# A change to a kernel

A Trainium2 kernel in raw Bass. Each change is traced through the code before it is run; then its result is given, and at the end why.

## The inputs

From the reference program:

~~~python
kernel_name = 'mk_conv_preact_d1_conv_nchw256_r2_ec796a'
_drawn_inputs = setup_inputs
def setup_inputs(seed: int=0):
    np.random.seed(seed)
    _w = jnp.asarray
    def _rec_inputs():
        import jax
        import jax.numpy as jnp
        _gk = jax.random.key(seed)
        x = -0.0002928 + 1 * jax.random.normal(jax.random.fold_in(_gk, 1), (4, 128, 32, 32), jnp.float32)
        return x
    x = _rec_inputs()
    def _L0_conv_setup():
        import jax, jax.numpy as jnp
        import numpy as np
        THRESHOLD = 10.0
        K = 24
        EPS = 1e-09
        BN_EPS = 1e-05
        key = jax.random.key(seed)
        k0, k1, k2, k3 = jax.random.split(key, 4)
        B, C, H, W = (4, 128, 32, 32)
        x = jax.random.normal(k0, (B, C, H, W), jnp.float32)
        fc_w = jax.random.normal(k1, (C, C), jnp.float32) * (1.0 / np.sqrt(C))
        fc_b = jax.random.normal(k2, (C,), jnp.float32) * 0.01
        dist_w = jax.random.normal(k3, (32, C), jnp.float32) * (1.0 / np.sqrt(C))
        bn_gamma = jnp.ones((C,), jnp.float32)
        bn_beta = jnp.zeros((C,), jnp.float32)
        return {'x': x, 'fc_w': fc_w, 'fc_b': fc_b, 'dist_w': dist_w, 'bn_gamma': bn_gamma, 'bn_beta': bn_beta}
    _L0_conv_all = _L0_conv_setup()
    _L0_conv_in = {k: v for k, v in _L0_conv_all.items() if k in ('fc_w', 'fc_b', 'dist_w', 'bn_gamma', 'bn_beta')}
    del _L0_conv_all
    return {'x': x, 'L0_conv_fc_w': _L0_conv_in['fc_w'], 'L0_conv_fc_b': _L0_conv_in['fc_b'], 'L0_conv_dist_w': _L0_conv_in['dist_w'], 'L0_conv_bn_gamma': _L0_conv_in['bn_gamma'], 'L0_conv_bn_beta': _L0_conv_in['bn_beta']}
def setup_inputs(seed=0):
    import zlib
    import numpy as np
    out = dict(_drawn_inputs(seed))
    spreads = {'L0_conv_bn_gamma': (1.0, 0.2), 'L0_conv_bn_beta': (0.0, 0.1)}
    factors = {}
    for name, (base, spread) in spreads.items():
        noise = np.random.default_rng([zlib.crc32(name.encode()), seed]).standard_normal(out[name].shape)
        drawn = base * np.exp(spread * noise) if base else spread * noise
        out[name] = jnp.asarray(drawn.astype(out[name].dtype))
    for name, factor in factors.items():
        out[name] = (out[name] * factor).astype(out[name].dtype)
    return out
~~~

## The kernel

This version passes the check below. Parts that the changes do not touch are left out, as marked.

~~~python
from contextlib import ExitStack
import concourse.bass as bass
from concourse import mybir
from concourse.alu_op_type import AluOpType as ALU
import numpy as np
ACT = mybir.ActivationFunctionType
AX = mybir.AxisListType
F32 = mybir.dt.float32
BF16 = mybir.dt.bfloat16
I32 = mybir.dt.int32
P = 128
B, C, N, E = 4, 128, 1024, 32
TILES = N // P
ALL = B * TILES
HALF = N // 2
TH = TILES // 2
PIECES = 3
NEAREST = 24
CHUNK = 64
CHUNKS = N // CHUNK
GROUP = 4
GN_EPS, BN_EPS, DEG_EPS = 1e-5, 1e-5, 1e-9
assert GN_EPS == BN_EPS
KEYS = 8
HS = TILES
SIGNS = 3
# ... lines 27 to 41 stand in the diff
SELF_MOST = 49.0
# ... lines 43 to 55 stand in the diff
    return c
def halves():
    return [(h, slice(h * HALF, (h + 1) * HALF)) for h in range(2)]
def build(nc, x, fc_wT, fc_b, dist_wide, gamma, beta, const, norm_rows, inv_rows, out):
    ctx = ExitStack()
    with ctx:
        def sb(name, shape, dt=F32):
            return ctx.enter_context(nc.sbuf_tensor(name, shape, dt))
# ... lines 64 to 67 left out
        x_sb = sb("x_sb", [P, B, N])
        xn = sb("xn", [P, B, N])
        y = xn
        cst = sb("cst", [P, C_END])
# ... lines 72 to 74 left out
        bias = sb("bias", [P, 1])
        ident_b = sb("ident_b", [P, P], BF16)
        gn_stats = sb("gn_stats", [P, B, 2, 6])
        gn_mv = sb("gn_mv", [P, B, 2])
        gn_dm = sb("gn_dm", [P, B])
        gn_q = sb("gn_q", [P, B])
        gn_nm = sb("gn_nm", [P, B])
        gn_sd = sb("gn_sd", [P, B])
# ... lines 83 to 88 stand in the diff
        nsq = sb("nsq", [P, B, TILES])
        vast = sb("vast", [P, TILES])
        noise = sb("noise", [P, B, TILES])
        x32 = sb("x32", [P, N])
        xr32 = sb("xr32", [P, N])
        xp = sb("xp", [P, 2, TILES, PIECES * C + 1], BF16)
        key = sb("key", [P, KEYS, N])
        cand = sb("cand", [P, 2, CHUNKS, 8])
# ... lines 97 to 102 stand in the diff
        H = sb("H", [P, HS, N], BF16)
        HT = sb("HT", [P, 2, TILES, N], BF16)
        cs = sb("cs", [P, B, TILES])
        picked = sb("picked", [P, 1])
        rdv = sb("rdv", [P, B, TILES])
        rde = sb("rde", [P, TILES])
        t32 = sb("t32", [P, N])
        tr32 = sb("tr32", [P, N])
# ... lines 111 to 117 stand in the diff
        pg = ps("pg", [P, 2, HALF])
        pt = ps("pt", [P, T_BANKS, HALF])
        po = ps("po", [P, 2, HALF])
# ... lines 121 to 138 stand in the diff
            if k < ALL:
# ... lines 140 to 156 stand in the diff
            sp.dma_start(cst[:, :], const).then_inc(s["const_in"], 16)
            sp.wait_ge(s["x_in0"], 32)
            sp.dma_start(x_sb[:, 1, :], x[1]).then_inc(s["x_in1"], 16)
            sp.dma_start(x_sb[:, 2:B, :], x[2:B].rearrange("b c n -> c b n")).then_inc(s["x_in23"], 16)
            def norms_out(b):
                sp.wait_ge(s["r_made"], 2 * (b + 1))
                sp.dma_start(norm_rows[b:b + 1, :], right[E:E + 1, b % 2, :]).then_inc(s["norm_out"], 16)
            def norms_in(b):
                sp.wait_ge(s["norm_out"], 16 * (b + 1))
                sp.dma_start(nsq[:, b, :], norm_rows[b, :].rearrange("(t p) -> p t", p=P),
                             allow_slow_non_contiguous=True).then_inc(s["norm_in"], 16)
            def inverse_out(b):
                sp.wait_ge(s["rdv_ready"], b + 1)
                sp.dma_start(inv_rows[b, :].rearrange("(t p) -> p t", p=P), rdv[:, b, :],
                             allow_slow_non_contiguous=True).then_inc(s["rdv_out"], 16)
            def inverse_in(b):
                if b > 1:
                    sp.wait_ge(s["o_used"], 2 * (b - 1))
                sp.wait_ge(s["rdv_out"], 16 * (b + 1))
                sp.dma_start(dvb[:, b % 2, :], inv_rows[b:b + 1, :].to_broadcast([P, N])).then_inc(s["dvb_in"], 16)
            def transpose(b, t):
                k = b * TILES + t
                if t == 0 and b > 1:
                    sp.wait_ge(s["o_ready"], 2 * (b - 1))
                sp.wait_ge(s["h_ready"], k + 1)
# ... lines 182 to 187 left out
            for b in range(B):
                for t in range(TILES):
                    transpose(b, t)
                    if b > 0 and t == 0:
                        inverse_in(b - 1)
                    if t == EMB_STEP - 1 and b + 2 < B:
# ... lines 194 to 210 stand in the diff
            group = cst[:, C_GROUP:C_GROUP + P]
# ... lines 212 to 221 stand in the diff
            def embed(b):
                p = pair["emb", b, 0]
                if b == 0:
                    pe.wait_ge(s["d_in"], 16)
                else:
                    pe.wait_ge(s["xn_ready"], b)
                for h, cols in halves():
                    if b == 0:
                        pe.wait_ge(s["xn0_ready"], h + 1)
                    bank_free(p, h)
                    pe.matmul(pg[:, h, :], dW[:, :], xn[:, b, cols], start=True, stop=False,
# ... lines 233 to 240 stand in the diff
                if b == 0:
                    pe.wait_ge(s["w_in"], 16 * 4)
                for h, _ in halves():
                    bank_free(p, h)
                    for i in range(TH):
                        n = h * HALF + i * P
                        mm = pe.matmul(pg[:, h, i * C:(i + 1) * C], xn[:, b, n:n + P], wT[:, :], start=True, stop=True,
                                       skip_group_check=True)
                    mm.then_inc(s["filled"], 1)
            def fill_key(b, t):
                p = pair["key", b, t]
                for h, cols in halves():
# ... lines 253 to 255 left out
                    if t == TH and h == 0:
                        pe.wait_ge(s["l_made"], 2 * b + 2)
                    bank_free(p, h)
                    rows = slice(h * SECOND, h * SECOND + ROWS)
# ... lines 260 to 270 stand in the diff
                    pe.wait_ge(s["x_lo"], 2 * (b + 1))
                    if b == 0:
                        pe.wait_ge(s["ones_cols"], 1)
                    if b > 0:
                        pe.wait_ge(s["t_scaled"], 2 * b)
                pe.wait_ge(s["h_ready"], k + 1)
                for j in range(TILES):
                    lhs = H[:, k % HS, j * P:(j + 1) * P]
                    at = j % T_BLOCKS * (C + 1)
                    for q in range(PIECES):
                        wide = C + 1 if q == 0 else C
                        mm = pe.matmul(pt[:, j // T_BLOCKS, at:at + wide], lhs, x_cols(b, t, q, wide),
                                       start=(t == 0 and j % T_BLOCKS == 0 and q == 0),
                                       stop=(t == TILES - 1 and q == PIECES - 1), skip_group_check=True)
# ... lines 285 to 323 stand in the diff
                    for kind, bb, tt in pairs_of_step(b, t):
                        if kind == "key":
                            fill_key(bb, tt)
                        if kind == "x":
# ... lines 328 to 333 stand in the diff
                        gather(*GATHER[b, t])
                    if t == EMB_STEP and b + 2 < B:
# ... lines 336 to 346 stand in the diff
            act.dma_start(dW[:, :], dist_wide).then_inc(s["d_in"], 16)
            act.dma_start(wT[:, :], fc_wT).then_inc(s["w_in"], 16)
            act.dma_start(bias[:, :], fc_b).then_inc(s["w_in"], 16)
            act.dma_start(gb[:, 0:1], gamma).then_inc(s["w_in"], 16)
            act.dma_start(gb[:, 1:2], beta).then_inc(s["w_in"], 16)
            act.wait_ge(s["setup"], 1)
# ... lines 353 to 359 stand in the diff
                    act.wait_ge(s["filled"], 2 * p + h + 1)
                    act.activation(esq[:, cols], pg[:, h, :], ACT.Square).then_inc(s["e_sq"], 1)
            def operands(b):
                for h, cols in halves():
                    act.wait_ge(s["n_filled"], 2 * b + h + 1)
                    if b > 1:
                        act.wait_ge(s["norm_out"], 16 * (b - 1))
                    act.activation(left[:, b % 2, cols], pg[:, h, :], ACT.Identity, scale=cst[:, C_LR:C_LR + 1],
                                   bias=cst[:, C_LR + 1:C_LR + 2]).then_inc(s["l_made"], 1)
                    if b > 0:
                        act.activation(right[:, b % 2, cols], pg[:, h, :], ACT.Identity, scale=cst[:, C_LR + 2:C_LR + 3],
                                       bias=cst[:, C_LR + 3:C_LR + 4]).then_inc(s["r_made"], 1)
                for h in range(2):
                    act.wait_ge(s["l_made"], 2 * b + h + 1)
                    act.wait_ge(s["r_made"], 2 * b + h + 1)
                    act.sem_inc(s["drained"], 1)
# ... lines 376 to 388 left out
            def x_middle(b):
                for h in range(2):
                    act.wait_ge(s["x_res"], 2 * b + h + 1)
                    act.activation(x_cols(b, slice(h * TH, (h + 1) * TH), 1),
                                   xr32[:, h * HALF:(h + 1) * HALF].rearrange("p (t c) -> p t c", c=C),
                                   ACT.Copy).then_inc(s["x_mid"], 1)
            def drain_key(b, t):
                p = pair["key", b, t]
                k = b * TILES + t
                for h, cols in halves():
                    act.wait_ge(s["filled"], 2 * p + h + 1)
                    if h == 0 and k >= KEYS:
                        act.wait_ge(s["key_used"], k - KEYS + 1)
                    act.activation(key[:, k % KEYS, cols], pg[:, h, :], ACT.Copy).then_inc(s["drained"], 1)
            def mark(k):
                b, t = divmod(k, TILES)
                act.wait_ge(s["limited"], k + 1)
                if k >= SIGNS:
                    act.wait_ge(s["clipped"], k - SIGNS + 1)
                act.activation(sign[:, k % SIGNS, :], key[:, k % KEYS, :], ACT.Sign, scale=-KEY_SCALE,
                               bias=thr[:, k % THRS:k % THRS + 1], accum_out=cs[:, b, t:t + 1]).then_inc(s["signed"], 1)
            def t_high(b):
                for h, cols in halves():
                    act.wait_ge(s["t_scaled"], 2 * b + h + 1)
                    if h == 0 and b > 1:
                        act.wait_ge(s["o_ready"], 2 * (b - 1))
                    act.activation(tp[:, b % 2, 0, cols], t32[:, cols], ACT.Copy).then_inc(s["t_hi"], 1)
            def t_middle(b):
# ... lines 417 to 438 stand in the diff
                        if kind == "key":
                            drain_key(bb, tt)
                        if kind == "x":
                            drain_x(bb)
                        if kind == "emb":
                            squares(bb)
# ... lines 445 to 469 stand in the diff
            def x_tiles(a, h):
                return a[:, h * HALF:(h + 1) * HALF].rearrange("p (t c) -> p t c", c=C)
            def x_piece(b, h, q):
                return x_cols(b, slice(h * TH, (h + 1) * TH), q)
# ... lines 474 to 478 left out
            def x_low(b):
                for h in range(2):
                    pool.wait_ge(s["x_mid"], 2 * b + h + 1)
                    pool.tensor_tensor(x_piece(b, h, 2), x_tiles(xr32, h), x_piece(b, h, 1), ALU.subtract)\
                        .then_inc(s["x_lo"], 1)
            def t_residual(b):
                for h, cols in halves():
                    pool.wait_ge(s["t_hi"], 2 * b + h + 1)
                    pool.tensor_tensor(tr32[:, cols], t32[:, cols], tp[:, b % 2, 0, cols], ALU.subtract)\
                        .then_inc(s["t_res"], 1)
            def t_low(b):
                for h, cols in halves():
                    pool.wait_ge(s["t_mid"], 2 * b + h + 1)
                    pool.tensor_tensor(tp[:, b % 2, 2, cols], tr32[:, cols], tp[:, b % 2, 1, cols], ALU.subtract)\
                        .then_inc(s["t_lo"], 1)
            def residual(b, h):
                pool.wait_ge(s["o_used"], 2 * b + h + 1)
# ... lines 496 to 502 stand in the diff
                pool.tensor_scalar(H[:, k % HS, :], sign[:, k % SIGNS, :], -1.0, -0.5, ALU.add, ALU.mult)\
                    .then_inc(s["clipped"], 1)
            pool.wait_ge(s["gscale"], 2)
# ... lines 506 to 538 stand in the diff
            def signal(ins):
                chain[0] += 1
                ins.then_inc(s["step"], 1)
                return chain[0]
            def link(ins):
                dve.wait_ge(s["step"], signal(ins))
            def group_stats(a, z):
                for b in range(a, z):
                    for h in range(2):
                        ins = dve.bn_stats(gn_stats[:, b, h, :], x_sb[:, b, h * HALF:(h + 1) * HALF])
                return signal(ins)
            def group_moments(a, z):
                for b in range(a, z):
                    ins = dve.bn_aggr(gn_mv[:, b, :], gn_stats[:, b, :, :])
# ... lines 553 to 560 stand in the diff
                dve.wait_ge(s["gsd"], k + 1)
                dve.reciprocal(gn_rs[:, a:z], gn_sd[:, a:z]).then_inc(s["gscale"], 1)
            def self_noise(b):
                dve.wait_ge(s["norm_in"], 16 * (b + 1))
                link(dve.tensor_scalar(vast[:, :], nsq[:, b, :], -SELF_MOST / SELF_NOISE, LOWEST, ALU.is_lt, ALU.mult))
                link(dve.scalar_tensor_tensor(noise[:, b, :], nsq[:, b, :], SELF_NOISE, vast[:, :], ALU.mult, ALU.add))
                link(dve.tensor_scalar(noise[:, b, :], noise[:, b, :], HIGHEST, None, ALU.min))
            def candidates(k, chunks):
                if 0 in chunks:
                    dve.wait_ge(s["drained"], 2 * pair["key", k // TILES, k % TILES] + 2)
                for c in chunks:
                    ins = dve.max(cand[:, k % 2, c, :], key[:, k % KEYS, c * CHUNK:(c + 1) * CHUNK])
                if CHUNKS - 1 in chunks:
                    signal(ins)
            def limit(k):
# ... lines 576 to 580 left out
                dve.wait_ge(s["step"], chain[0])
                for r in range(3):
                    found = signal(dve.max(top[:, r, :], src))
                    ahead(4 * r, 4 * r + 2)
                    dve.wait_ge(s["step"], found)
                    if r < 2:
                        dst = cwork[:, r, :]
                        replaced = signal(dve.match_replace(dst, top[:, r, :], src, 2 * FIRST_OUT))
# ... lines 589 to 594 stand in the diff
                    read_flag(k - LAG)
# ... lines 596 to 603 stand in the diff
                under = dve.value_load(least[0:1, k % THRS:k % THRS + 1].bitcast(I32))
                with dve.If(under < UNDER_BITS):
# ... lines 606 to 608 left out
                dve.sem_inc(s["h_ready"], 1)
                dve.sem_inc(s["key_used"], 1)
            def pick(k):
# ... lines 612 to 614 left out
                def then(ins):
                    steps[0] += 1
                    ins.then_inc(s["slow_step"], 1)
                    dve.wait_ge(s["slow_step"], steps[0])
# ... lines 619 to 629 left out
                dve.sem_clear(s["slow_step"])
            def scale_t(b):
# ... lines 632 to 635 left out
                for js, banks, n in ((slice(0, full * T_BLOCKS), slice(0, full), T_BLOCKS),
                                     (slice(full * T_BLOCKS, TILES), slice(full, T_BANKS), TILES - full * T_BLOCKS)):
                    cols = pt[:, banks, C:n * (C + 1):C + 1]
                    ins = dve.tensor_scalar(rde[:, js].rearrange("p (a n) -> p a n", n=n), cols, DEG_EPS, None, ALU.max)
                link(ins)
                link(dve.reciprocal(rde[:, :], rde[:, :]))
                for h, groups in enumerate(T_GROUPS):
                    for j, n in groups:
                        blocks = pt[:, j // T_BLOCKS, j % T_BLOCKS * (C + 1):(j % T_BLOCKS + n) * (C + 1)]
                        ins = dve.tensor_tensor(t32[:, j * C:(j + n) * C].rearrange("p (j c) -> p j c", c=C),
                                                blocks.rearrange("p (j c) -> p j c", c=C + 1)[:, :, 0:C],
                                                rde[:, j:j + n].unsqueeze(2).to_broadcast([P, n, C]), ALU.mult)
                    ins.then_inc(s["t_scaled"], 1)
            def split_last_t(b):
                for h, cols in halves():
                    dve.wait_ge(s["t_hi"], 2 * b + h + 1)
                    dve.tensor_tensor(tr32[:, cols], t32[:, cols], tp[:, b % 2, 0, cols], ALU.subtract)\
                        .then_inc(s["t_res"], 1)
                for h, cols in halves():
                    dve.wait_ge(s["t_mid"], 2 * b + h + 1)
                    dve.tensor_tensor(tp[:, b % 2, 2, cols], tr32[:, cols], tp[:, b % 2, 1, cols], ALU.subtract)\
                        .then_inc(s["t_lo"], 1)
            def invert_dv(b):
# ... lines 659 to 672 stand in the diff
            dve.memset(xp[:, :, :, C:C + 1], 1.0).then_inc(s["ones_cols"], 1)
            dve.wait_ge(s["x_in0"], 32)
            dve.wait_ge(s["step"], group_stats(0, 1))
            group_moments(0, 1)
            group_scale(0, 0, 1)
            group_inverse(0, 0, 1)
            dve.wait_ge(s["gscale"], 1)
            for h, cols in halves():
# ... lines 681 to 699 stand in the diff
                    if k == TILES - 2:
                        self_noise(1)
# ... lines 702 to 734 stand in the diff
            dve.wait_ge(s["stats_done"], 1)
            link(dve.tensor_tensor(centre[:, 0:1], bn_mv[:, 0:1], bias[:, :], ALU.add))
            dve.tensor_tensor(centre[:, 1:2], bias[:, :], centre[:, 0:1], ALU.subtract)
            dve.wait_ge(s["bn_sd"], 1)
            link(dve.reciprocal(bn_s[:, 1:2], bn_s[:, 0:1]))
# ... lines 740 to 751 stand in the diff
    dist_wide = np.zeros((C, P), np.float32)
    dist_wide[:, 0:E] = np.transpose(L0_conv_dist_w)
    dist_wide[:, SECOND:SECOND + E] = np.transpose(L0_conv_dist_w)
    arrays = {
        "x": np.ascontiguousarray(x).reshape(B, C, N),
# ... lines 757 to 772 left out
~~~

## The check

Each version is built for the chip and then run in the instruction-level simulator with its race detector on. The run must end, and the outputs must be finite and agree with the reference within bounds. A version can fail by a data race, a semaphore race, a deadlock, NaN or inf, wrong values, a read of memory that it has not written, or a refusal by the build. The simulator fills memory that was never written with NaN and refuses most reads of bytes that still belong to an earlier tile.

## Change 1, to the kernel above

~~~diff
--- before.py
+++ after.py
@@ -27,15 +27,15 @@
 THRS = 4
 LAG = 2
 AHEAD = 5
-X_STEP, EMB_STEP = 3, 5
+X_STEP, EMB_STEP, EMB_FIRST = 3, 6, 1
 T_BLOCKS = HALF // (C + 1)
 T_BANKS = -(-TILES // T_BLOCKS)
-POOL_SUMS = (1, 2)
 ROWS = E + 2
 SECOND = P // 2
 LAST_IN = -float(np.nextafter(np.float32(100), np.float32(200))) / 2
 FIRST_OUT = -float(np.nextafter(np.float32(-2 * LAST_IN), np.float32(200))) / 2
-UNDER = N - 2 * NEAREST - 0.5
+FULL = N - 2 * NEAREST
+UNDER = P * FULL - 0.5
 UNDER_BITS = int(np.float32(UNDER).view(np.int32))
 KEY_SCALE = float(np.nextafter(np.float32(1), np.float32(0)))
 SELF_NOISE = 2.0 ** -11
@@ -43,13 +43,16 @@
 LOWEST = -3.0e38
 HIGHEST = -1.0e-20
 C_GROUP, C_IDENT, C_SQ, C_LR = 0, P, 2 * P, 3 * P
-C_END = C_LR + 4
+C_ONE = C_LR + 4
+C_END = C_ONE + 1
 def constants():
     c = np.zeros((P, C_END), np.float32)
     c[:, C_GROUP:C_GROUP + P] = np.kron(np.eye(P // GROUP), np.full((GROUP, GROUP), 1.0 / GROUP))
     c[:, C_IDENT:C_IDENT + P] = np.eye(P)
+    c[:, C_ONE] = 1.0
     for row in (0, SECOND):
-        c[row:row + E, C_SQ + row + E:C_SQ + row + E + 2] = -0.5
+        for copy in (0, SECOND):
+            c[row:row + E, C_SQ + copy + E:C_SQ + copy + E + 2] = -0.5
         c[row:row + E, C_LR] = c[row:row + E, C_LR + 2] = 1.0
         c[row + E, C_LR + 1] = c[row + E + 1, C_LR] = 1.0
         c[row + E, C_LR + 2] = c[row + E + 1, C_LR + 3] = 1.0
@@ -83,6 +86,7 @@
         gn_rs = sb("gn_rs", [P, B])
         eps_col = sb("eps_col", [P, 1])
         warm = sb("warm", [P, 1])
+        filler = sb("filler", [P, HALF], BF16)
         esq = sb("esq", [P, N])
         left = sb("left", [P, 2, N])
         right = sb("right", [P, 2, N])
@@ -97,6 +101,7 @@
         cwork = sb("cwork", [P, 2, CHUNKS * 8])
         top = sb("top", [P, 3, 8])
         thr = sb("thr", [P, THRS])
+        low = sb("low", [P, THRS])
         least = sb("least", [P, THRS])
         work = sb("work", [P, N])
         sign = sb("sign", [P, SIGNS, N], BF16)
@@ -111,7 +116,7 @@
         tp = sb("tp", [P, 2, PIECES, N], BF16)
         dvb = sb("dvb", [P, 2, N])
         prod = sb("prod", [P, 2, HALF])
-        bn_st = sb("bn_st", [P, B * 2, 6])
+        bn_st = sb("bn_st", [P, B * 2 + 1, 6])
         bn_mv = sb("bn_mv", [P, 2])
         centre = sb("centre", [P, 2])
         bn_s = sb("bn_s", [P, 4])
@@ -121,18 +126,19 @@
         misc = ps("misc", [P, HALF])
         names = ("const_in d_in w_in x_in0 x_in1 x_in23 out_done setup ones_cols gstat gmean gdm gvar gsd gscale "
                  "xn0_ready xn_ready filled drained e_sq n_filled l_made r_made norm_out norm_in x_hi x_res x_mid "
-                 "x_lo limited signed flagged flag_read clipped key_used h_ready h_used t_scaled t_hi t_res "
-                 "t_mid t_lo rdv_ready rdv_out dvb_in o_ready o_used y_ready step slow_step stats_done bn_sd "
-                 "bn_affine silu_done sum_dve sum_pool").split()
+                 "x_lo limited signed lowered flagged flag_read clipped key_used h_ready h_used t_scaled t_hi t_res "
+                 "t_mid t_lo rdv_ready rdv_out dvb_in spread dvb_made o_ready o_used y_ready step slow_step stats_done bn_sd "
+                 "bn_affine silu_done summed filler_set").split()
         s = {n: sem("s_" + n) for n in names}
         ht_in = [sem(f"s_ht_in{t}") for t in range(TILES)]
         def x_cols(b, t, q, wide=C):
             at = q * C + (q > 0)
             return xp[:, b % 2, t, at:at + wide]
         T_GROUPS = [[(0, 3), (3, 1)], [(4, 2), (6, 2)]]
+        g_sums = [misc, misc, po[:, 0, :]]
         block = ctx.enter_context(nc.Block())
         first_pairs = [("emb", 0, 0), ("key", 0, 0), ("key", 0, 1), ("x", 0, 0), ("key", 0, 2), ("key", 0, 3),
-                       ("emb", 1, 0), ("key", 0, 4)]
+                       ("key", 0, 4)]
         def pairs_of_step(b, t):
             got = []
             k = b * TILES + t + AHEAD
@@ -140,17 +146,29 @@
                 got.append(("key", k // TILES, k % TILES))
             if t == X_STEP and b + 1 < B:
                 got.append(("x", b + 1, 0))
+            if b == 0 and t == EMB_FIRST:
+                got.append(("emb", 1, 0))
             if t == EMB_STEP and b + 2 < B:
                 got.append(("emb", b + 2, 0))
             return got
         pair = {f: p for p, f in enumerate(first_pairs + [f for b in range(B) for t in range(TILES)
                                                            for f in pairs_of_step(b, t)])}
-        GATHER = {(b, t): (g, n) for b in range(B) for t in range(TILES) for g, n in
-                  ([(b - 1, 12)] if b == B - 1 and t >= 4 else
-                   [(b - 1, 8)] if b > 0 and t >= 4 else
-                   [(b - 2, 8)] if b > 1 and t < 2 else [])}
-        def silus_before(b, h):
-            return [1, 2, 3, 3, 4, 4, 5, 6][2 * b + h]
+        GATHER = {}
+        for b in range(1, B):
+            for t in range(3, TILES):
+                GATHER[b, t] = (b - 1, 10 if b == B - 1 and t > 3 else 8)
+            if b + 1 < B:
+                GATHER[b + 1, 0] = (b - 1, 8)
+        def parts(b):
+            return [(0, HALF), (HALF, 3 * HALF // 2), (3 * HALF // 2, N)] if b == B - 1 else [(0, HALF), (HALF, N)]
+        def out_bank(b, i):
+            a, z = parts(b)[i]
+            return ([pg[:, 0, :], pg[:, 1, :], misc] if b == B - 1 else [po[:, 0, :], po[:, 1, :]])[i][:, 0:z - a]
+        SILUS = [(b, a, z) for b in range(B) for a, z in ([(0, HALF), (HALF, N)] if b == 0 else
+                                                          parts(b) if b == B - 1 else [(0, N)])]
+        SUMS = [(b, a, z) for b in range(B) for a, z in parts(b)]
+        def silus_before(b, z):
+            return 1 + [sb == b and sa < z <= sz for sb, sa, sz in SILUS].index(True)
         @block.sync
         def _(sp):
             sp.dma_start(x_sb[:, 0, 0:HALF], x[0, :, 0:HALF]).then_inc(s["x_in0"], 16)
@@ -194,17 +212,12 @@
                         norms_out(b + 2)
                     if t == EMB_STEP and b + 2 < B:
                         norms_in(b + 2)
-                    if t == TILES - 1:
+                    if t == TILES - 1 and b < B - 1:
                         inverse_out(b)
-            inverse_in(B - 1)
-            sums = {"sum_dve": 0, "sum_pool": 0}
-            for b in range(B):
-                for h, cols in halves():
-                    by = "sum_pool" if h == 1 and b in POOL_SUMS else "sum_dve"
-                    sums[by] += 1
-                    sp.wait_ge(s[by], sums[by])
-                    sp.dma_start(out[b, :, cols], y[:, b, cols]).then_inc(s["out_done"], 16)
-            sp.wait_ge(s["out_done"], 16 * 2 * B)
+            for i, (b, a, z) in enumerate(SUMS):
+                sp.wait_ge(s["summed"], i + 1)
+                sp.dma_start(out[b, :, a:z], y[:, b, a:z]).then_inc(s["out_done"], 16)
+            sp.wait_ge(s["out_done"], 16 * len(SUMS))
         @block.tensor
         def _(pe):
             ident = cst[:, C_IDENT:C_IDENT + P]
@@ -212,10 +225,10 @@
             sqsum = cst[:, C_SQ:C_SQ + P]
             def group_means(k, a, z):
                 pe.wait_ge(s["gstat"], k + 1)
-                pe.matmul(misc[:, 0:z - a], group, gn_mv[:, a:z, 0], start=True, stop=True).then_inc(s["gmean"], 1)
+                pe.matmul(g_sums[k][:, 0:z - a], group, gn_mv[:, a:z, 0], start=True, stop=True).then_inc(s["gmean"], 1)
             def group_variances(k, a, z):
                 pe.wait_ge(s["gdm"], k + 1)
-                pe.matmul(misc[:, B:B + z - a], group, gn_q[:, a:z], start=True, stop=True).then_inc(s["gvar"], 1)
+                pe.matmul(g_sums[k][:, B:B + z - a], group, gn_q[:, a:z], start=True, stop=True).then_inc(s["gvar"], 1)
             def bank_free(p, h):
                 if p > 0:
                     pe.wait_ge(s["drained"], 2 * (p - 1) + h + 1)
@@ -233,8 +246,9 @@
                               skip_group_check=True).then_inc(s["filled"], 1)
             def norms(b):
                 for h, cols in halves():
+                    rows = slice(h * SECOND, h * SECOND + E)
                     pe.wait_ge(s["e_sq"], 2 * b + h + 1)
-                    pe.matmul(pg[:, h, :], sqsum, esq[:, cols], start=False, stop=True,
+                    pe.matmul(pg[:, h, :], sqsum[rows, :], esq[rows, cols], start=False, stop=True,
                               skip_group_check=True).then_inc(s["n_filled"], 1)
             def fill_x(b):
                 p = pair["x", b, 0]
@@ -260,11 +274,11 @@
                     pe.matmul(pg[:, h, :], left[rows, b % 2, t * P:(t + 1) * P], right[rows, b % 2, cols],
                               start=True, stop=True).then_inc(s["filled"], 1)
             def flag(k):
-                pe.wait_ge(s["signed"], k + 1)
+                pe.wait_ge(s["lowered"], k + 1)
                 if k > 0:
                     pe.wait_ge(s["flag_read"], k)
-                pe.matmul(misc[0:1, 0:P], cs[:, k // TILES, k % TILES:k % TILES + 1], ident, start=True, stop=True)\
-                    .then_inc(s["flagged"], 1)
+                pe.matmul(misc[0:1, 0:1], low[:, k % THRS:k % THRS + 1], cst[:, C_ONE:C_ONE + 1], start=True,
+                          stop=True).then_inc(s["flagged"], 1)
             def scatter(k):
                 b, t = divmod(k, TILES)
                 if t == 0:
@@ -285,39 +299,60 @@
                 mm.then_inc(s["h_used"], 1)
             gathered = [0] * B
             def gather(b, n):
-                banks = pg if b == B - 1 else po
                 for i in range(gathered[b], gathered[b] + n):
-                    h, q, j = i // (PIECES * TILES), i // TILES % PIECES, i % TILES
+                    part, q, j = i // (PIECES * TILES), i // TILES % PIECES, i % TILES
+                    a, z = parts(b)[part]
                     if i == 0:
                         for t in range(TILES):
                             pe.wait_ge(ht_in[t], 16 * (b + 1))
                         if b == B - 1:
                             pe.wait_ge(s["drained"], 2 * len(pair))
+                            pe.wait_ge(s["flag_read"], ALL)
                     if q == 0 and j == 0 and 0 < b < B - 1:
-                        pe.wait_ge(s["o_used"], 2 * (b - 1) + h + 1)
-                    if h == 0 and j % TH == 0:
+                        pe.wait_ge(s["o_used"], 2 * (b - 1) + part + 1)
+                    if part == 0 and j % TH == 0:
                         pe.wait_ge(s[("t_hi", "t_mid", "t_lo")[q]], 2 * b + j // TH + 1)
-                    mm = pe.matmul(banks[:, h, :], tp[:, b % 2, q, j * C:(j + 1) * C],
-                                   HT[:, b % 2, j, h * HALF:(h + 1) * HALF],
-                                   start=(j == 0 and q == 0), stop=(j == TILES - 1 and q == PIECES - 1))
+                    mm = pe.matmul(out_bank(b, part), tp[:, b % 2, q, j * C:(j + 1) * C],
+                                   HT[:, b % 2, j, a:z], start=(j == 0 and q == 0),
+                                   stop=(j == TILES - 1 and q == PIECES - 1), skip_group_check=True)
                     if q == PIECES - 1 and j == TILES - 1:
                         mm.then_inc(s["o_ready"], 1)
                 gathered[b] += n
+            def spread_inverse(b):
+                pe.wait_ge(s["rdv_ready"], b + 1)
+                for h in range(2):
+                    pe.wait_ge(s["o_used"], 2 * (b - 1) + h + 1)
+                    for i in range(TH):
+                        t = h * TH + i
+                        mm = pe.matmul(po[:, h, i * P:(i + 1) * P], rdv[:, b, t:t + 1].to_broadcast([P, P]), ident,
+                                       start=True, stop=True, skip_group_check=True)
+                    mm.then_inc(s["spread"], 1)
+            def keep_busy(n):
+                for i in range(n):
+                    pe.matmul(po[:, i % 2, :], filler[:, 0:P], filler[:, :], start=True, stop=True,
+                              skip_group_check=True)
+            pe.wait_ge(s["filler_set"], 1)
+            keep_busy(12)
             pe.wait_ge(s["const_in"], 16)
             group_means(0, 0, 1)
+            keep_busy(2)
             group_variances(0, 0, 1)
+            keep_busy(4)
             embed(0)
             norms(0)
+            group_means(1, 1, 2)
+            keep_busy(3)
             fill_key(0, 0)
+            group_variances(1, 1, 2)
             fill_key(0, 1)
-            group_means(1, 1, B)
+            keep_busy(2)
             fill_x(0)
             fill_key(0, 2)
-            group_variances(1, 1, B)
+            keep_busy(3)
             fill_key(0, 3)
-            embed(1)
-            norms(1)
+            keep_busy(3)
             fill_key(0, 4)
+            keep_busy(3)
             for b in range(B):
                 for t in range(TILES):
                     k = b * TILES + t
@@ -328,6 +363,10 @@
                             fill_x(bb)
                         if kind == "emb":
                             embed(bb)
+                    if k == EMB_FIRST:
+                        norms(1)
+                    if k <= LAG:
+                        keep_busy(3)
                     if k > LAG:
                         scatter(k - LAG - 1)
                     if (b, t) in GATHER:
@@ -336,11 +375,16 @@
                         norms(b + 2)
                     if k > 0:
                         flag(k - 1)
+                    if k == 2:
+                        group_means(2, 2, B)
+                    if k == 3:
+                        group_variances(2, 2, B)
             scatter(ALL - 3)
             flag(ALL - 1)
             scatter(ALL - 2)
             scatter(ALL - 1)
-            gather(B - 1, 2 * PIECES * TILES)
+            spread_inverse(B - 1)
+            gather(B - 1, len(parts(B - 1)) * PIECES * TILES)
         @block.scalar
         def _(act):
             act.dma_start(x_sb[:, 0, HALF:N], x[0, :, HALF:N]).then_inc(s["x_in0"], 16)
@@ -353,7 +397,7 @@
             act.activation(warm[:, :], eps_col[:, :], ACT.Sqrt)
             def group_sd(k, a, z):
                 act.wait_ge(s["gvar"], k + 1)
-                act.activation(gn_sd[:, a:z], misc[:, B:B + z - a], ACT.Sqrt, bias=eps_col[:, :]).then_inc(s["gsd"], 1)
+                act.activation(gn_sd[:, a:z], g_sums[k][:, B:B + z - a], ACT.Sqrt, bias=eps_col[:, :]).then_inc(s["gsd"], 1)
             def squares(b):
                 p = pair["emb", b, 0]
                 for h, cols in halves():
@@ -417,22 +461,26 @@
                 for h, cols in halves():
                     act.wait_ge(s["t_res"], 2 * b + h + 1)
                     act.activation(tp[:, b % 2, 1, cols], tr32[:, cols], ACT.Copy).then_inc(s["t_mid"], 1)
+            def spread_copy(b):
+                for h, cols in halves():
+                    act.wait_ge(s["spread"], h + 1)
+                    act.activation(dvb[:, b % 2, cols], po[:, h, :], ACT.Copy).then_inc(s["dvb_made"], 1)
             group_sd(0, 0, 1)
             squares(0)
             operands(0)
             drain_key(0, 0)
+            group_sd(1, 1, 2)
             drain_key(0, 1)
             drain_x(0)
             drain_key(0, 2)
-            group_sd(1, 1, B)
+            x_middle(0)
             drain_key(0, 3)
-            x_middle(0)
-            squares(1)
-            operands(1)
             drain_key(0, 4)
             for b in range(B):
                 for t in range(TILES):
                     k = b * TILES + t
+                    if k == 4:
+                        group_sd(2, 2, B)
                     if k > 0:
                         mark(k - 1)
                     for kind, bb, tt in pairs_of_step(b, t):
@@ -445,25 +493,24 @@
                             operands(bb)
                     if t == X_STEP + 1 and b + 1 < B:
                         x_middle(b + 1)
+                    if b > 0 and t == 2:
+                        t_high(b - 1)
                     if b > 0 and t == 3:
-                        t_high(b - 1)
-                    if b > 0 and t == 4:
                         t_middle(b - 1)
             mark(ALL - 1)
             t_high(B - 1)
             t_middle(B - 1)
+            spread_copy(B - 1)
             act.wait_ge(s["stats_done"], 1)
             act.activation(bn_s[:, 0:1], bn_mv[:, 1:2], ACT.Sqrt, bias=eps_col[:, :]).then_inc(s["bn_sd"], 1)
             act.wait_ge(s["bn_affine"], 1)
-            for b in range(B):
-                for h, cols in halves() if b in (0, B - 1) else [(0, slice(0, N))]:
-                    act.activation(y[:, b, cols], y[:, b, cols], ACT.Silu, scale=bn_s[:, 2:3],
-                                   bias=bn_s[:, 3:4]).then_inc(s["silu_done"], 1)
+            for b, a, z in SILUS:
+                act.activation(y[:, b, a:z], y[:, b, a:z], ACT.Silu, scale=bn_s[:, 2:3],
+                               bias=bn_s[:, 3:4]).then_inc(s["silu_done"], 1)
         @block.gpsimd
         def _(pool):
+            pool.memset(filler[:, :], 1.0).then_inc(s["filler_set"], 1)
             pool.memset(eps_col[:, :], GN_EPS).then_inc(s["setup"], 1)
-            pool.wait_ge(s["const_in"], 16)
-            pool.tensor_copy(ident_b[:, :], cst[:, C_IDENT:C_IDENT + P]).then_inc(s["setup"], 1)
             def normalise(b):
                 pool.tensor_scalar(xn[:, b, :], x_sb[:, b, :], gn_nm[:, b:b + 1], gn_rs[:, b:b + 1],
                                    ALU.add, ALU.mult).then_inc(s["xn_ready"], 1)
@@ -496,7 +543,12 @@
                 pool.tensor_tensor(y[:, b, h * HALF:(h + 1) * HALF], prod[:, h, :], xn[:, b, h * HALF:(h + 1) * HALF],
                                    ALU.add).then_inc(s["y_ready"], 1)
             def adjacency(k):
+                b, t = divmod(k, TILES)
                 pool.wait_ge(s["signed"], k + 1)
+                if k >= THRS:
+                    pool.wait_ge(s["flagged"], k - THRS + 1)
+                pool.tensor_scalar(low[:, k % THRS:k % THRS + 1], cs[:, b, t:t + 1], float(FULL), -float(N), ALU.min,
+                                   ALU.max).then_inc(s["lowered"], 1)
                 if k >= HS:
                     pool.wait_ge(s["h_used"], k - HS + 1)
                     pool.wait_ge(ht_in[k % HS], 16 * (k // HS))
@@ -506,33 +558,34 @@
             pool.wait_ge(s["x_in1"], 16)
             normalise(1)
             x_residual(0)
-            pool.wait_ge(s["x_in23"], 16)
-            normalise(2)
             x_low(0)
-            normalise(3)
+            pool.wait_ge(s["const_in"], 16)
+            pool.tensor_copy(ident_b[:, :], cst[:, C_IDENT:C_IDENT + P]).then_inc(s["setup"], 1)
             for b in range(B):
                 for t in range(TILES):
                     k = b * TILES + t
                     if k > 0:
                         adjacency(k - 1)
+                    if k == EMB_STEP - 1:
+                        pool.wait_ge(s["gscale"], 3)
+                        pool.wait_ge(s["x_in23"], 16)
+                        normalise(2)
+                    if k == EMB_STEP:
+                        normalise(3)
                     if t == X_STEP and b + 1 < B:
                         x_residual(b + 1)
                     if t == X_STEP + 1 and b + 1 < B:
                         x_low(b + 1)
+                    if b > 0 and t == 2:
+                        t_residual(b - 1)
                     if b > 0 and t == 3:
-                        t_residual(b - 1)
-                    if b > 0 and t == 4:
                         t_low(b - 1)
-                    if b > 1 and t == 0:
-                        residual(b - 2, 0)
-                    if b > 1 and t == 3:
+                    if b > 0 and t == 6:
+                        residual(b - 1, 0)
+                    if b > 1 and t == 1:
                         residual(b - 2, 1)
             adjacency(ALL - 1)
-            for h in range(2):
-                residual(B - 2, h)
-            for b in POOL_SUMS:
-                pool.wait_ge(s["silu_done"], silus_before(b, 1))
-                pool.tensor_tensor(y[:, b, HALF:N], y[:, b, HALF:N], x_sb[:, b, HALF:N], ALU.add).then_inc(s["sum_pool"], 1)
+            residual(B - 2, 1)
         @block.vector
         def _(dve):
             chain = [0]
@@ -553,8 +606,8 @@
                 ins.then_inc(s["gstat"], 1)
             def group_scale(k, a, z):
                 dve.wait_ge(s["gmean"], k + 1)
-                dve.tensor_tensor(gn_dm[:, a:z], gn_mv[:, a:z, 0], misc[:, 0:z - a], ALU.subtract)
-                link(dve.tensor_scalar(gn_nm[:, a:z], misc[:, 0:z - a], -1.0, None, ALU.mult))
+                dve.tensor_tensor(gn_dm[:, a:z], gn_mv[:, a:z, 0], g_sums[k][:, 0:z - a], ALU.subtract)
+                link(dve.tensor_scalar(gn_nm[:, a:z], g_sums[k][:, 0:z - a], -1.0, None, ALU.mult))
                 link(dve.tensor_tensor(gn_q[:, a:z], gn_dm[:, a:z], gn_dm[:, a:z], ALU.mult))
                 dve.tensor_tensor(gn_q[:, a:z], gn_q[:, a:z], gn_mv[:, a:z, 1], ALU.add).then_inc(s["gdm"], 1)
             def group_inverse(k, a, z):
@@ -589,6 +642,8 @@
                         ahead(4 * r + 2, 4 * r + 4)
                         dve.wait_ge(s["step"], replaced)
                         src = dst
+                if k == 0:
+                    self_noise(0)
                 dve.tensor_scalar(thr[:, k % THRS:k % THRS + 1], top[:, 2, 7:8], LAST_IN, noise[:, b, t:t + 1],
                                   ALU.max, ALU.min).then_inc(s["limited"], 1)
                 if k >= LAG:
@@ -596,8 +651,7 @@
                 ahead(10, CHUNKS)
             def read_flag(k):
                 dve.wait_ge(s["flagged"], k + 1)
-                dve.tensor_reduce(least[0:1, k % THRS:k % THRS + 1], misc[0:1, 0:P], AX.X, ALU.min)\
-                    .then_inc(s["flag_read"], 1)
+                dve.tensor_copy(least[0:1, k % THRS:k % THRS + 1], misc[0:1, 0:1]).then_inc(s["flag_read"], 1)
             def release(k):
                 dve.wait_ge(s["flag_read"], k + 1)
                 dve.wait_ge(s["clipped"], k + 1)
@@ -659,14 +713,18 @@
                 link(dve.tensor_scalar(rdv[:, b, :], cs[:, b, :], -0.5, N / 2, ALU.mult, ALU.add))
                 link(dve.tensor_scalar(rdv[:, b, :], rdv[:, b, :], DEG_EPS, None, ALU.max))
                 dve.reciprocal(rdv[:, b, :], rdv[:, b, :]).then_inc(s["rdv_ready"], 1)
-            def out_half(b, h):
-                dve.wait_ge(s["o_ready"], 2 * b + h + 1)
+            def out_part(b, i):
+                a, z = parts(b)[i]
+                dve.wait_ge(s["o_ready"], 2 * b + i + 1)
                 if b > 0:
-                    dve.wait_ge(s["y_ready"], 2 * (b - 1) + h + 1)
-                dve.wait_ge(s["dvb_in"], 16 * (b + 1))
-                banks = pg if b == B - 1 else po
-                dve.tensor_tensor(prod[:, h, :], banks[:, h, :], dvb[:, b % 2, h * HALF:(h + 1) * HALF],
-                                  ALU.mult).then_inc(s["o_used"], 1)
+                    dve.wait_ge(s["y_ready"], 2 * (b - 1) + a // HALF + 1)
+                if b < B - 1:
+                    dve.wait_ge(s["dvb_in"], 16 * (b + 1))
+                else:
+                    dve.wait_ge(s["dvb_made"], a // HALF + 1)
+                dve.tensor_tensor(prod[:, a // HALF, a % HALF:a % HALF + z - a],
+                                  out_bank(b, i), dvb[:, b % 2, a:z], ALU.mult)\
+                    .then_inc(s["o_used"], 1)
             def y_stats(b, h):
                 dve.wait_ge(s["y_ready"], 2 * b + h + 1)
                 return dve.bn_stats(bn_st[:, 2 * b + h, :], y[:, b, h * HALF:(h + 1) * HALF])
@@ -681,19 +739,16 @@
                 dve.tensor_scalar(xn[:, 0, cols], x_sb[:, 0, cols], gn_nm[:, 0:1], gn_rs[:, 0:1], ALU.add, ALU.mult)\
                     .then_inc(s["xn0_ready"], 1)
             dve.wait_ge(s["x_in1"], 16)
-            group_stats(1, 2)
+            dve.wait_ge(s["step"], group_stats(1, 2))
+            group_moments(1, 2)
             for h, cols in halves():
                 dve.wait_ge(s["n_filled"], h + 1)
                 dve.wait_ge(s["l_made"], h + 1)
                 dve.tensor_scalar(right[:, 0, cols], pg[:, h, :], cst[:, C_LR + 2:C_LR + 3], cst[:, C_LR + 3:C_LR + 4],
                                   ALU.mult, ALU.add).then_inc(s["r_made"], 1)
-            dve.wait_ge(s["x_in23"], 16)
-            dve.wait_ge(s["step"], group_stats(2, B))
-            group_moments(1, B)
+            group_scale(1, 1, 2)
             candidates(0, range(CHUNKS))
-            group_scale(1, 1, B)
-            self_noise(0)
-            group_inverse(1, 1, B)
+            group_inverse(1, 1, 2)
             for b in range(B):
                 for t in range(TILES):
                     k = b * TILES + t
@@ -702,33 +757,42 @@
                     if b > 0 and b + 1 < B and t == TILES - 1:
                         self_noise(b + 1)
                     limit(k)
+                    if k == 0:
+                        dve.wait_ge(s["x_in23"], 16)
+                        dve.wait_ge(s["step"], group_stats(2, B))
+                        group_moments(2, B)
+                    if k == 2:
+                        group_scale(2, 2, B)
+                    if k == 4:
+                        group_inverse(2, 2, B)
                     if k >= LAG:
                         release(k - LAG)
                     if b > 0 and t == LAG - 1:
                         invert_dv(b - 1)
                     if b > 0 and t == LAG:
                         scale_t(b - 1)
-                    if b > 0 and t == TILES - 1:
-                        out_half(b - 1, 0)
-                    if b > 1 and t == 2:
-                        out_half(b - 2, 1)
-                    if b > 1 and t == 4:
+                    if b > 0 and t == 6:
+                        out_part(b - 1, 0)
+                    if b > 1 and t == 1:
+                        out_part(b - 2, 1)
+                    if b > 1 and t == 3:
                         y_stats(b - 2, 0)
                         y_stats(b - 2, 1)
             for k in range(ALL - LAG, ALL):
                 read_flag(k)
                 release(k)
             invert_dv(B - 1)
-            out_half(B - 2, 1)
+            out_part(B - 2, 1)
             scale_t(B - 1)
             split_last_t(B - 1)
             for h in range(2):
                 y_stats(B - 2, h)
-            for h, cols in halves():
-                out_half(B - 1, h)
-                dve.wait_ge(s["o_used"], 2 * B - 1 + h)
-                link(dve.tensor_tensor(y[:, B - 1, cols], prod[:, h, :], xn[:, B - 1, cols], ALU.add))
-                ins = dve.bn_stats(bn_st[:, 2 * (B - 1) + h, :], y[:, B - 1, cols])
+            for i, (a, z) in enumerate(parts(B - 1)):
+                out_part(B - 1, i)
+                dve.wait_ge(s["o_used"], 2 * (B - 1) + i + 1)
+                link(dve.tensor_tensor(y[:, B - 1, a:z], prod[:, a // HALF, a % HALF:a % HALF + z - a],
+                                       xn[:, B - 1, a:z], ALU.add))
+                ins = dve.bn_stats(bn_st[:, 2 * (B - 1) + i, :], y[:, B - 1, a:z])
             link(ins)
             dve.bn_aggr(bn_mv[:, :], bn_st[:, :, :]).then_inc(s["stats_done"], 1)
             dve.wait_ge(s["w_in"], 16 * 4)
@@ -740,12 +804,9 @@
             link(dve.tensor_tensor(bn_s[:, 2:3], bn_s[:, 1:2], gb[:, 0:1], ALU.mult))
             link(dve.tensor_tensor(bn_s[:, 0:1], bn_s[:, 2:3], centre[:, 1:2], ALU.mult))
             dve.tensor_tensor(bn_s[:, 3:4], gb[:, 1:2], bn_s[:, 0:1], ALU.add).then_inc(s["bn_affine"], 1)
-            for b in range(B):
-                for h, cols in halves():
-                    if h == 0 or b not in POOL_SUMS:
-                        dve.wait_ge(s["silu_done"], silus_before(b, h))
-                        dve.tensor_tensor(y[:, b, cols], y[:, b, cols], x_sb[:, b, cols], ALU.add)\
-                            .then_inc(s["sum_dve"], 1)
+            for b, a, z in SUMS:
+                dve.wait_ge(s["silu_done"], silus_before(b, z))
+                dve.tensor_tensor(y[:, b, a:z], y[:, b, a:z], x_sb[:, b, a:z], ALU.add).then_inc(s["summed"], 1)
 def kernel(x, L0_conv_fc_w, L0_conv_fc_b, L0_conv_dist_w, L0_conv_bn_gamma, L0_conv_bn_beta):
     import concourse.bacc as bacc
     from concourse.bass_utils import run_bass_kernel_spmd
~~~

### Trace

1. The diff, in order.
- Constants: `EMB_STEP` goes 5→6, `EMB_FIRST=1` is new, `UNDER=P*FULL-0.5`, and `C_ONE` is a new `cst` column. `C_SQ` now carries both copies in each row block.
- Buffers: `filler`, `low`, and `bn_st` with 9 rows. Semaphores: `lowered`, `spread`, `dvb_made`, `summed`, `filler_set`.
- Tables: `g_sums`, pair order, `GATHER`, `parts`, `out_bank`, `SILUS`, `SUMS`.
- Sync: `inverse_out(3)` and `inverse_in(3)` are gone, and there are nine output DMAs.
- Tensor: group sums in three batches, `norms` on 32 rows, a 1x1 flag, a new gather split, `spread_inverse`, `keep_busy`.
- Scalar: `group_sd` placement, `spread_copy`, and t_high/t_middle one step earlier.
- Gpsimd: `low`, late `normalise(2/3)`, `ident_b` copied later, residuals moved.
- Vector: `self_noise(0)` inside `limit(0)`, split group statistics, `out_part`, and all the sums.

2. Norms. `sqsum[rows]` for h=0 is rows 0:32, for h=1 rows 64:96. Each block now has -0.5 in columns 32:34 and 96:98, so one 32-row contraction gives both copies. Starts 0 and 64 are legal tile starts. `embed` has written 128 partitions of the same bank, so its bits are set for `start=False`, and `e_sq` separates the Scalar read from the write. The values match.

3. Flag. FULL = 1024-48 = 976. Each `low` value is capped at 976, so all good rows sum to 124928. One deficit of 1 gives 124927, below UNDER = 124927.5. Every value is exact in fp32, and negative sums have negative int bits. `low` is written after `signed`, PE waits `lowered` k+1, and reuse of a slot waits `flagged` k-3. The misc write for flag k waits `flag_read` k. `cst[:, C_ONE]` is filled by `constants()`. This closes.

4. Do the group sums collide in misc or po? Batch 1's mean waits `gstat` 2, which Vector gives after `group_inverse(0)` has waited `gsd` 1, so the Scalar read of misc is over. `flag(0)` waits `lowered` 1 ← `signed` 1, issued on Scalar after `group_sd(1)`. Batch 2 uses po bank 0, columns 0:2 and 4:6. `keep_busy` last runs at k=2, before `group_means(2)`; the variance at k=3 waits `gdm` 3, which follows Vector's read. The next po write is `gather(0)` at k=11, behind `t_hi` 1, issued after `group_sd(2)` on strictly FIFO Scalar. No collision.

5. Does batch 2 deadlock? Vector k=0 gives `gstat` 3; PE k=2 gives `gmean` 3; Vector k=2 `group_scale`; PE k=3 `gvar` 3; Scalar k=4 start `gsd` 3; Vector k=4 `gscale` 3; Pool k=5 `normalise(2)`. PE step 3 needs scatter(0), hence `h_ready` 1 from Vector k=2, and flag(2), hence Scalar `mark(2)` at its step 3. Vector step 4 needs key 5, drained at Scalar step 0. All dependencies point backward. `embed(2)` at k=6 waits `xn_ready` 2, and `embed(3)` at k=14 waits 3.

6. Could moving `self_noise(0)` spoil the shared `norm_in`? It waits 16. `norms_in(1)` needs `r_made` 4 from `operands(1)` at Scalar k=1, after `mark(0)` has waited `limited` 1, which follows `self_noise(0)`. So the second DMA cannot help the first wait. `norms_in(2)` follows transpose(0,6), needing `h_ready` 7 from Vector k=8, while `self_noise(1)` is at k=6. `norms_in(3)` needs `h_ready` 15 from k=16, after `self_noise(2)` at k=15. Each wait has only its own increments.

7. left/right ring. `operands(1)` at k=1 precedes key (1,0) at k=3. `operands(2)` at k=6 follows key (0,7), filled at k=2; `operands(3)` at k=14 follows key (1,7) at k=10. `norm_out` waits guard the outgoing row.

8. Gather. For b=0: five steps of 8 at k=11..15 plus k=16 make 48. For b=2: 8+4*10 = 48. The last has 3*24 = 72. At k=11 `t_hi` comes from Scalar k=10. Scalar k=10 waits `t_scaled`, which needs PE scatter(7) at step 10; its `h_ready` 8 comes from Vector k=9. `t_mid` comes from Scalar 11 and `t_lo` from Pool 11. In b=3, q=2 starts at i=16 in step 28, and `t_lo` comes from Pool 27. Part 1 of b=2 starts in step 29 and needs `o_used` 4, from Vector k=25.

9. Residual order. Vector parts come at k=14,17,22,25,30 and the tail; Pool residuals at the same steps, in order (0,0),(0,1),(1,0),(1,1),(2,0),(2,1). `out_part(0,0)` at k=14 needs `o_ready` 1 from PE k=13. `out_part(0,1)` at k=17 needs PE k=16. `out_part(1,0)` waits `y_ready` 1, so prod is free. Batch 2's DVB load waits `o_used` 2, protecting slot 0.

10. Last batch. `spread_inverse(3)` waits `rdv_ready` 4 and `o_used` 5 and 6; Vector issues `out_part(2,1)` before `scale_t(3)`, whose matmuls precede the spread on PE. The product is sum_k rdv[k]*ident[k,n] = rdv[n], 4*128 = 512 columns per bank. Scalar reads bank h after `spread` h+1. dvb slot 1 was last read by b=1 (`o_used` 4). The gather fills pg0 with 512 columns and pg1 and misc with 256 each, after all `drained` and `flag_read` 32. `out_part` waits `o_ready` 7,8,9 and `y_ready` 5,6,6; prod slices do not overlap.

11. Statistics. Indices 6,7,8 fill the nine rows of `bn_st`; counts are 512 seven times, then 256 twice. Does `bn_aggr` weigh by count? The Trainium skill does not say; each 6-value record is used as written by `bn_stats`, and a record carrying its counts makes this correct. Some doubt stays.

12. Tail. `silus_before`: (0,512)→1, (0,1024)→2, b=1→3, b=2→4, b=3→5,6,7, matching seven SILUS. SUMS has 2+2+2+3 = 9 entries, and `out_done` waits 144. The comprehension's `sb` is local to it.

13. `ident_b` is now ready only after `x_low(0)`. No printed line reads it or waits for `setup` 2; unprinted lines decide any other use. `filler` is memset before `filler_set`, which PE awaits. PSUM stays at 2+3+2+1 = 8 banks, and SBUF grows by about 1.1 KiB to roughly 200 KiB, below the skill's 208 KiB (page "SBUF — State Buffer").

14. Weighing: no fault is established. The riskiest new access is the last gather's third part into misc, closed by `pe.wait_ge(s["flag_read"], ALL)`; next is the po reuse in `spread_inverse`, closed by its `o_used` waits. Remaining doubt lies in unequal `bn_aggr` counts and the late `ident_b`. The forecast is a pass.

Verdict before the run: it passes the check (chance of passing: 82 in 100).

### Result

The version passed the check. It also gave the right result on a Trainium2 chip.

## Why change 1 passed

A near version failed with a data race:

~~~text
PsumBankConflict: PSUM bank conflict (core 0): DVE READ(pg) and the earlier PE WRITE(pg) both use PSUM bank 1, partitions 0-31, and nothing orders them: the earlier instruction is PE instruction #1180 and engine DVE is only synchronized with PE instructions through #1159.
Prior Instruction I-1640 :  PE Matmult out=[dt.float32@pg_set+768:[[1024, 128], [1, 256]]] in=[dt.bfloat16@HT_set+13056:[[16384, 128], [1, 256]], dt.bfloat16@tp_set+5632:[[6144, 128], [1, 128]]] start_tensor_calc=False stop_tensor_calc=False tile_size=(128, 128) tile_position=(0, 0) 
[cut]
~~~

From that version to this one:

~~~diff
--- before.py
+++ after.py
@@ -162,4 +162,7 @@
         def parts(b):
             return [(0, HALF), (HALF, 3 * HALF // 2), (3 * HALF // 2, N)] if b == B - 1 else [(0, HALF), (HALF, N)]
+        def out_bank(b, i):
+            a, z = parts(b)[i]
+            return ([pg[:, 0, :], pg[:, 1, :], misc] if b == B - 1 else [po[:, 0, :], po[:, 1, :]])[i][:, 0:z - a]
         SILUS = [(b, a, z) for b in range(B) for a, z in ([(0, HALF), (HALF, N)] if b == 0 else
                                                           parts(b) if b == B - 1 else [(0, N)])]
@@ -297,5 +300,4 @@
             gathered = [0] * B
             def gather(b, n):
-                banks = pg if b == B - 1 else po
                 for i in range(gathered[b], gathered[b] + n):
                     part, q, j = i // (PIECES * TILES), i // TILES % PIECES, i % TILES
@@ -306,9 +308,10 @@
                         if b == B - 1:
                             pe.wait_ge(s["drained"], 2 * len(pair))
+                            pe.wait_ge(s["flag_read"], ALL)
                     if q == 0 and j == 0 and 0 < b < B - 1:
                         pe.wait_ge(s["o_used"], 2 * (b - 1) + part + 1)
                     if part == 0 and j % TH == 0:
                         pe.wait_ge(s[("t_hi", "t_mid", "t_lo")[q]], 2 * b + j // TH + 1)
-                    mm = pe.matmul(banks[:, a // HALF, a % HALF:a % HALF + z - a], tp[:, b % 2, q, j * C:(j + 1) * C],
+                    mm = pe.matmul(out_bank(b, part), tp[:, b % 2, q, j * C:(j + 1) * C],
                                    HT[:, b % 2, j, a:z], start=(j == 0 and q == 0),
                                    stop=(j == TILES - 1 and q == PIECES - 1), skip_group_check=True)
@@ -720,7 +723,6 @@
                 else:
                     dve.wait_ge(s["dvb_made"], a // HALF + 1)
-                banks = pg if b == B - 1 else po
                 dve.tensor_tensor(prod[:, a // HALF, a % HALF:a % HALF + z - a],
-                                  banks[:, a // HALF, a % HALF:a % HALF + z - a], dvb[:, b % 2, a:z], ALU.mult)\
+                                  out_bank(b, i), dvb[:, b % 2, a:z], ALU.mult)\
                     .then_inc(s["o_used"], 1)
             def y_stats(b, h):
~~~

The riskiest place is the last batch's output, now cut in three: `parts(3)` gives 0:512, 512:768 and 768:1024. Vector reads part 1 as soon as `o_ready` reaches 8, while the tensor engine goes on with part 2. In this version `out_bank` sends part 1 to `pg[:, 1, :]` and part 2 to `misc`, so the read and the following writes use different banks. `misc` is safe to overwrite because `pe.wait_ge(s["flag_read"], ALL)` waits until Vector has copied all 32 flags out of it.

The near version indexed `banks[:, a // HALF, a % HALF:a % HALF + z - a]`. For part 2 that is `pg`, bank index 1, columns 256:512. The message shows that write, `pg_set+768` with 256 columns, against a DVE read of `pg` in PSUM bank 1. Its operand offsets, `HT_set+13056` and `tp_set+5632`, give q = 2 and j = 4 of part 2, the 21st matmul of that part. DVE is synchronized through #1159, which is 21 before #1180 and so part 1's last matmul: the read is part 1's `out_part`, whose wait reaches no further. The columns differ but the bank is the same. The message states the rule, and the PSUM page states it for the chip by bank and quadrant, whatever the columns. The changed `out_bank` lines remove the sharing.

The trace in hindsight. Step 10 decided it: it put the three parts in "pg0 with 512 columns and pg1 and misc with 256 each" and named the `drained` and `flag_read` waits; it did not say that sharing a bank was the danger. Step 14 ranked the `misc` write first.

Step 9 holds: Pool's k=17 branch needs b > 1, as does Vector's `out_part(b - 2, 1)`, so `(0,1)` falls at k=17 with b=2 on both engines, and the listed order holds too. 

The result settles step 11's doubt on unequal counts. Step 13 rested on left-out lines for `ident_b`, and its "roughly 200 KiB" on a total not formed; the pass settles that SBUF fits.

To carry over. When an output is split finer so that one engine reads a piece while the tensor engine fills the next, check that the two pieces lie in different PSUM banks, and that any bank borrowed for this waits for its last earlier reader.
